# A change to a kernel

A Trainium2 kernel in Tile for eight cores. Each change is traced through the code before it is run; then its result is given, and at the end why.

## The inputs

From the reference program:

~~~python
kernel_name = 'mk_vit_tower_d1_tok_img4096_r4_60071d'
~~~

The reference program's inputs, by name, type and shape, before any split over the cores:

~~~text
x: bfloat16 [16, 128, 64, 2]
L0_tok_log_dt: bfloat16 [128]
L0_tok_B: bfloat16 [128, 64, 2]
L0_tok_inv_A_real: bfloat16 [128, 64]
L0_tok_A_imag: bfloat16 [128, 64]
L0_attn_wq: bfloat16 [4096, 1024]
L0_attn_wk: bfloat16 [1024, 1024]
L0_attn_wv: bfloat16 [1024, 1024]
L0_attn_wo: bfloat16 [1024, 4096]
L0_ffn_W: bfloat16 [1024, 1024]
L0_ffn_bias: bfloat16 [1024]
L0_ffn_A: bfloat16 [16, 16, 1024]
L0_ffn_Bf: bfloat16 [16, 1024, 16]
L0_ffn_coeffs: bfloat16 [16]
L0_ffn_scales: bfloat16 [16]
~~~

## The kernel

This version passes the check below.

~~~python
import math
from contextlib import ExitStack
import numpy as np
from concourse import mybir
from concourse.libnrt import CoreAddress
from concourse.replica_groups import get_dma_mask_from_physical, logical_to_physical_core_id
F32 = mybir.dt.float32
BF = mybir.dt.bfloat16
I32 = mybir.dt.int32
I16 = mybir.dt.int16
ACT = mybir.ActivationFunctionType
ALU = mybir.AluOpType
AX = mybir.AxisListType
ET = mybir.EngineType
R8 = ("core_a", "core_b", "hbm")
GROUPS = [list(range(8))]
MAGIC = 12582912.0
TURN = 4294967296.0
NK = 18
def input_shard_spec():
    return {
        "x": (None, R8, None, None),
        "L0_tok_log_dt": (R8,),
        "L0_tok_B": (R8, None, None),
        "L0_tok_inv_A_real": (R8, None),
        "L0_tok_A_imag": (R8, None),
        "L0_attn_wq": (R8, None),
        "L0_attn_wk": (R8, None),
        "L0_attn_wv": (R8, None),
        "L0_attn_wo": (R8, None),
        "L0_ffn_W": (R8, None),
        "L0_ffn_Bf": (None, R8, None),
    }
def _to_rank0(arm):
    rank = arm.logical % 8
    phys = [logical_to_physical_core_id(arm.logical - rank + r, arm.node_id_4) for r in range(8)]
    masks = [get_dma_mask_from_physical(p, phys[0]) for p in phys]
    return rank, CoreAddress.from_physical(phys[0]), masks
def _consts():
    p = np.arange(128)
    im = p >= 64
    inv = 1.0 / 10000.0 ** (np.arange(0, 128, 2, dtype=np.float64) / 128)
    ang = np.arange(128)[None, :] * inv[p % 64][:, None]
    f = np.zeros((128, 256), np.float32)
    f[:, 0:128] = np.cos(ang).T
    f[:, 128:256] = (np.sin(ang) * np.where(p < 64, -1.0, 1.0)[:, None]).T
    m = np.where(np.arange(128)[None, :] <= p[:, None], 0.0, -1e30).astype(np.float32)
    def q(t):
        return np.int64(t * TURN).astype(np.uint32).view(np.int32)
    k = np.concatenate([128 * np.arange(8), 128 * np.arange(8), [1, 1]])
    c = np.zeros((128, 76), np.int32)
    c[:, 0:7] = np.arange(7)
    c[:, 7:25] = k
    c[:, 25:33] = q(0.25)
    c[:64, 41] = q(0.25)
    c[64:, 42] = q(0.75)
    c[:, 43] = np.where(im, q(0.5), q(0.25)) + (2 << 16)
    g = c.view(np.float32)
    g[:, 44:62] = np.concatenate([128.0 * np.arange(8), [4, 8, 16, 32, 64, 96], np.arange(4)])
    g[:, 70] = np.where(im, 0.0, -1.0)
    g[:, 71] = np.where(im, 1.0, 0.0)
    g[:, 72] = 1e-5
    g[:, 73] = 1.0
    g[:, 74] = -0.5
    return f, c, m
def kernel(tc, ins, outs):
    nc = tc.nc
    ctx = ExitStack()
    V, S, G, T = nc.vector, nc.scalar, nc.gpsimd, nc.tensor
    out = outs[0]
    cf_np, ci_np, cm_np = _consts()
    cf_d = nc.inline_tensor(cf_np, name="cst_f")
    ci_d = nc.inline_tensor(ci_np, name="cst_i")
    with tc.sbuf_pool(name="const", bufs=1) as cp, tc.sbuf_pool(
        name="work", bufs=2
    ) as wp, tc.sbuf_pool(name="nat", bufs=7) as np_, tc.psum_pool(name="mm", bufs=4) as pmm, tc.psum_pool(
        name="sc", bufs=2
    ) as psc, tc.psum_pool(name="tr", bufs=2) as ptr:
        cf = cp.tile([128, 256], F32, name="cf")
        cb = cp.tile([128, 256], BF, name="cb")
        ci = cp.tile([128, 76], I32, name="ci")
        cif = ci[:].bitcast(F32)
        ident = cb[:, 0:128]
        ones = cb[:, 128:256]
        eps = cif[:, 72:73]
        cmask = cp.tile([128, 128], F32, name="cmask")
        wv_all = cp.tile([128, 8, 8, 128], BF, name="wv_all")
        wk_all = cp.tile([128, 8, 8, 128], BF, name="wk_all")
        wq_all = [cp.tile([128, 8, 8, 128], BF, name=f"wq_all{j}") for j in range(4)]
        wo_all = [cp.tile([128, 8, 8, 128], BF, name="wo_all0")]
        xT = cp.tile([128, 8, 2, 8, 16], BF, name="xT")
        shared = [wv_all, wk_all, *wq_all, *wo_all, xT]
        bias_b = cp.tile([128, 1024], BF, name="bias_b")
        early = tc.sbuf_pool(name="early", bufs=1)
        ep = early.__enter__()
        ctx.enter_context(tc.manual_schedule(engines={ET.PE, ET.Activation, ET.DVE, ET.Pool, ET.SP}))
        ld_b = ep.tile([128, 16], BF, name="ld_b")
        prm_b = ep.tile([16, 4, 2, 64], BF, name="prm_b")
        xn = ep.tile([128, 2, 128], BF, name="xn")
        nat = {}
        def load_nat(name, ap, eng=nc.sync):
            if name not in nat:
                nat[name] = np_.tile([128, 1024], BF, name="nat")
            eng.dma_start(out=nat[name][:], in_=ap)
        for name in ("wv", "wk"):
            nat[name] = np_.tile([128, 1024], BF, name="nat")
        def load_a(i, nm, eng):
            eng.dma_start(out=prm_b[:, i], in_=ins[nm][:, :].unsqueeze(1).to_broadcast([16, 2, 64]))
        nc.sync.dma_start(out=ld_b[:], in_=ins["L0_tok_log_dt"][:].partition_broadcast(128))
        V.memset(ident, 0.0)
        G.affine_select(
            out=ident, in_=ident, compare_op=ALU.not_equal, fill=1.0, base=0, pattern=[[-1, 128]], channel_multiplier=1
        )
        V.memset(ones, 1.0 / 1024)
        load_a(1, "L0_tok_A_imag", nc.sync)
        load_a(0, "L0_tok_inv_A_real", nc.sync)
        nc.sync.dma_start(out=ci[:], in_=ci_d[:, :])
        load_nat("wk", ins["L0_attn_wk"][:, :])
        nc.sync.dma_start(
            out=prm_b[:, 2:4].rearrange("h a b n -> h (a b n)").rearrange("h (a f) -> h a f", a=2),
            in_=ins["L0_tok_B"][:, :, :].rearrange("h n r -> h (n r)").unsqueeze(1).to_broadcast([16, 2, 128]),
        )
        xrow = ins["x"][:, :, :, :].rearrange("c h n r -> (c h) (n r)").rearrange("(t p) f -> p t f", p=128)
        for t in range(2):
            nc.sync.dma_start(out=xn[:, t], in_=xrow[:, t])
        load_nat("wv", ins["L0_attn_wv"][:, :])
        for j in range(4):
            load_nat(f"wq{j}", ins["L0_attn_wq"][j * 128 : (j + 1) * 128, :])
        for j in range(4):
            load_nat(f"wo{j}", ins["L0_attn_wo"][:, j * 1024 : (j + 1) * 1024])
        snds = {}
        wkp = []
        msum = ep.tile([128, 128], BF, name="msum")
        def centre_sum(name):
            dst = snds[name] = np_.tile([128, 1024], BF, name="snd")
            nm = snds[name + "m"] = wp.tile([128, 1], F32, name="nmean")
            S.activation(dst[:], nat[name][:], ACT.Copy, scale=-1.0 / 1024, accum_out=nm[:])
        def centre(name, eng=V):
            w = nat[name]
            eng.tensor_scalar(w[:], w[:], snds[name + "m"][:], None, op0=ALU.add)
        def flip(name, pool=ptr):
            p = snds[name + "p"] = pool.tile([128, 1024], BF, name={ptr: "tr", pmm: "mm", psc: "sc"}[pool])
            for a in range(8):
                T.transpose(p[:, a * 128 : (a + 1) * 128], nat[name][:, a * 128 : (a + 1) * 128], ident)
        def sum_wk():
            p = snds["wks"] = ptr.tile([128, 128], F32, name="tr")
            for a in range(8):
                T.matmul(
                    p[:], lhsT=nat["wk"][:, a * 128 : (a + 1) * 128], rhs=ident, start=a == 0, stop=a == 7
                )
        def flip_wk():
            for q in range(2):
                p = pmm.tile([128, 512], F32, name="mm")
                for i in range(4):
                    a = q * 4 + i
                    o = p[:, i * 128 : (i + 1) * 128]
                    T.matmul(o, lhsT=nat["wk"][:, a * 128 : (a + 1) * 128], rhs=ident, start=True, stop=False)
                    T.matmul(o, lhsT=ones, rhs=msum[:], start=False, stop=True)
                wkp.append(p)
        def evict_wk(q):
            S.activation(snds["wk"][:, q * 512 : (q + 1) * 512], wkp[q][:], ACT.Copy)
        def send_part(name, dst, k, a0, a1):
            d = dst[:, :, a0:a1]
            inc = cc1.remote_dma_broadcast_einops(
                d.rearrange("p r a o -> p r (a o)"), snds[name][:, a0 * 128 : a1 * 128], remote_sem=cc1.sems[k],
                repeat="R p f -> S p R f",
            )
            cc1.wait_inc(cc1.sems[k], inc, acquire=[d])
        def evict(name, eng):
            if name in ("wo1", "wo2", "wo3"):
                snds[name] = nat[name]
            elif name not in snds:
                snds[name] = np_.tile([128, 1024], BF, name="snd")
            p = snds.pop(name + "p")
            if eng is V:
                V.tensor_copy(snds[name][:], p[:])
            else:
                S.activation(snds[name][:], p[:], ACT.Copy)
        def ag(cc, k, dst, src):
            inc = cc.remote_dma_broadcast_einops(
                dst[:].rearrange("p r a o -> p r (a o)"), src[:], remote_sem=cc.sems[k], repeat="R p f -> S p R f"
            )
            cc.wait_inc(cc.sems[k], inc, acquire=[dst[:]])
        cm1 = tc.collective(replica_groups=GROUPS, shared_outs=[t[:] for t in shared], sems=11)
        cc1 = cm1.__enter__()
        sem_of = {"wq0": 3, "wq1": 4, "wq2": 5, "wq3": 6, "wo0": 7}
        dst_of = {"wo0": wo_all[0]}
        dst_of.update({f"wq{j}": wq_all[j] for j in range(4)})
        def send1(name):
            ag(cc1, sem_of[name], dst_of[name], snds.pop(name))
        sm = ep.tile([128, 24, 16], F32, name="sm")
        def s_(i, n=1):
            return sm[:, i] if n == 1 else sm[:, i : i + n]
        dt = s_(0)
        S.activation(dt, ld_b[:], ACT.Exp)
        pt = psc.tile([128, 512], F32, name="sc")
        pb = pmm.tile([128, 512], F32, name="mm")
        def spread(o, lhsT):
            T.matmul(o, lhsT=lhsT, rhs=ident[0:16, 0:16], start=True, stop=True)
        pa_ = ptr.tile([128, 512], F32, name="tr")
        for k, p in ((1, pa_), (0, pt)):
            spread(p[:, 0:16], prm_b[:, k].rearrange("h a n -> h (a n)"))
        bri = prm_b[:, 2:4].rearrange("h a b n -> h (a b n)").rearrange("h (m r) -> h m r", r=2)
        for i, r in enumerate((0, 1, 0)):
            spread(pb[:, i * 16 : (i + 1) * 16], bri[:, :, r])
        ar, prm, t0, t1 = s_(1), s_(2, 4), s_(6), s_(7)
        ai = s_(2)
        Fi = ep.tile([128, 16], I32, name="Fi")
        S.activation(ar, pt[:, 0:16], ACT.Exp)
        V.scalar_tensor_tensor(t0, in0=pa_[:, 0:16], scalar=TURN / (2 * math.pi), in1=dt, op0=ALU.mult, op1=ALU.mult)
        V.tensor_scalar(t1, t0, MAGIC * TURN, MAGIC * TURN, op0=ALU.add, op1=ALU.subtract)
        V.tensor_tensor(Fi[:], t0, t1, op=ALU.subtract)
        S.activation(ai, pa_[:, 0:16], ACT.Copy)
        dar = s_(8)
        V.scalar_tensor_tensor(dar, in0=ar, scalar=-1.0, in1=dt, op0=ALU.mult, op1=ALU.mult)
        sum_wk()
        xri = ep.tile([128, 2, 16, 16, 2], BF, name="xri")
        px = psc.tile([128, 512], F32, name="sc")
        for u in range(2):
            for t in range(2):
                for r in range(2):
                    T.matmul(
                        px[u * 64 : (u + 1) * 64, (r * 2 + t) * 128 : (r * 2 + t + 1) * 128],
                        lhsT=xn[:, t].rearrange("p (m r) -> p m r", r=2)[:, :, r],
                        rhs=ident,
                        start=True,
                        stop=True,
                    )
        FK = ep.tile([128, 7, 16], I32, name="FK")
        pa = ep.tile([128, NK, 16], I32, name="pa")
        qg = ep.tile([128, 18, 16], F32, name="qg")
        qa, ge = qg[:, 0:8], qg[:, 8:14]
        mf = ep.tile([128, 16, 32], F32, name="mf", tag="dm")
        G.tensor_tensor(
            qg[:], dar.unsqueeze(1).to_broadcast([128, 18, 16]),
            cif[:, 44:62].unsqueeze(2).to_broadcast([128, 18, 16]), op=ALU.mult,
        )
        S.activation(mf[:, :, 0:4].rearrange("p h k -> p k h"), qg[:, 14:18], ACT.Exp)
        S.activation(qg[:, 0:14], qg[:, 0:14], ACT.Exp)
        G.tensor_tensor(
            pa[:, 8:16], Fi[:].unsqueeze(1).to_broadcast([128, 8, 16]),
            ci[:, 7:15].unsqueeze(2).to_broadcast([128, 8, 16]), op=ALU.mult,
        )
        G.tensor_tensor(
            pa[:, 16:18], Fi[:].unsqueeze(1).to_broadcast([128, 2, 16]),
            ci[:, 41:43].unsqueeze(2).to_broadcast([128, 2, 16]), op=ALU.add,
        )
        G.tensor_tensor(
            pa[:, 0:8], pa[:, 8:16], ci[:, 25:26].unsqueeze(2).to_broadcast([128, 8, 16]), op=ALU.add
        )
        sq, hs_, ri, pab = s_(9, 2), s_(11), s_(12), s_(13, 2)
        al, be, al2 = s_(15), s_(16), s_(17)
        pcd = s_(18, 2)
        side = [
            lambda: V.tensor_tensor(sq, s_(1, 2), s_(1, 2), op=ALU.mult),
            lambda: V.tensor_tensor(hs_, s_(9), s_(10), op=ALU.add),
            lambda: V.reciprocal(ri, hs_),
            lambda: V.scalar_tensor_tensor(
                sq, in0=s_(1, 2), scalar=2.0, in1=ri.unsqueeze(1).to_broadcast([128, 2, 16]), op0=ALU.mult, op1=ALU.mult
            ),
            lambda: V.tensor_tensor(pab, sq, pb[:, 0:32].rearrange("p (a h) -> p a h", a=2), op=ALU.mult),
            lambda: V.tensor_tensor(pcd, sq, pb[:, 16:48].rearrange("p (a h) -> p a h", a=2), op=ALU.mult),
            lambda: V.tensor_tensor(al, s_(14), s_(13), op=ALU.subtract),
            lambda: V.tensor_tensor(be, s_(18), s_(19), op=ALU.add),
            lambda: V.tensor_copy(al2, al),
        ]
        SIDE = [side[0:1], side[1:2], side[2:3], side[3:4], side[4:5], side[5:7], []]
        FH = ep.tile([128, 7, 16], I16, name="FH")
        ph = ep.tile([128, 128, 8], I32, name="ph")
        ph16 = ph[:].bitcast(I16)
        F32H = FH[:].bitcast(I32)
        V.tensor_copy(FH[:, 0], Fi[:].bitcast(I16).rearrange("p (h t) -> p h t", t=2)[:, :, 1])
        V.tensor_copy(ph16[:, 0], ci[:].bitcast(I16)[:, 87:88].to_broadcast([128, 16]))
        V.tensor_tensor(
            FK[:], Fi[:].unsqueeze(1).to_broadcast([128, 7, 16]),
            ci[:, 0:7].unsqueeze(2).to_broadcast([128, 7, 16]), op=ALU.logical_shift_left,
        )
        for e in range(7):
            k = 1 << e
            V.tensor_tensor(
                ph[:, k : 2 * k], ph[:, 0:k], F32H[:, e].unsqueeze(1).to_broadcast([128, k, 8]), op=ALU.add,
            )
            if e == 0:
                V.tensor_copy(FH[:, 1:7], FK[:, 1:7].bitcast(I16).rearrange("p e (h t) -> p e h t", t=2)[:, :, :, 1])
            for f in SIDE[e]:
                f()
        mb = ep.tile([128, 16, 128], BF, name="mb")
        def grow(e):
            k = 4 << e
            G.tensor_tensor(
                mf[:, :, k : 2 * k], mf[:, :, 0:k], ge[:, e].unsqueeze(2).to_broadcast([128, 16, k]), op=ALU.mult,
            )
        def grow3(hs):
            n = hs.stop - hs.start
            G.tensor_tensor(
                mb[:, hs, 32:128].rearrange("p h (j k) -> p h j k", j=3),
                mf[:, hs].unsqueeze(2).to_broadcast([128, n, 3, 32]),
                ge[:, 3:6, hs].rearrange("p j h -> p h j").unsqueeze(3).to_broadcast([128, n, 3, 32]),
                op=ALU.mult,
            )
        SC = 2 * math.pi / TURN * (1 - 2.0**-22)
        zs = ep.tile([128, NK, 16], F32, name="zs")
        vb = ep.tile([128, 16, 128], BF, name="vb")
        S.activation(zs[:], pa[:], ACT.Sin, scale=SC)
        snds["wk"] = np_.tile([128, 1024], BF, name="snd")
        S.activation(msum[:], snds["wks"][:], ACT.Copy, scale=-1.0)
        def sine(hs):
            S.activation(
                vb[:, hs].rearrange("p h b -> p b h"), ph16[:, :, hs], ACT.Sin, scale=SC * 65536
            )
        sine(slice(0, 8))
        for r in range(2):
            S.activation(
                xri[:, r].rearrange("p h c t -> p c h t"),
                px[:, r * 256 : (r + 1) * 256]
                .rearrange("p (c h) -> p c h", c=16)
                .unsqueeze(3)
                .to_broadcast([128, 16, 16, 2]),
                ACT.Copy,
            )
        zb = ep.tile([128, 2, 8, 16], BF, name="zb")
        for e in range(3):
            grow(e)
            if e == 1:
                G.tensor_tensor(zb[:, 1], zs[:, 8:16], qa, op=ALU.mult)
        X = zs[:, 16:18]
        V.tensor_tensor(X, X, mf[:, :, 1].unsqueeze(1).to_broadcast([128, 2, 16]), op=ALU.mult)
        for f in side[7:]:
            f()
        V.tensor_tensor(zb[:, 0], zs[:, 0:8], qa, op=ALU.mult)
        V.tensor_tensor(X, X, cif[:, 70:72].unsqueeze(2).to_broadcast([128, 2, 16]), op=ALU.add)
        sb = ep.tile([128, 3, 16], BF, name="sb")
        xa, xb = s_(9, 2), s_(11, 2)
        V.tensor_tensor(xb, X, s_(16, 2), op=ALU.mult)
        V.tensor_tensor(xa, X, s_(15, 2), op=ALU.mult)
        V.tensor_tensor(sb[:, 1], s_(11), s_(12), op=ALU.subtract)
        V.tensor_tensor(
            sb[:, 0:3:2], s_(9).unsqueeze(1).to_broadcast([128, 2, 16]), s_(10).unsqueeze(1).to_broadcast([128, 2, 16]),
            op=ALU.add,
        )
        flip("wv", pmm)
        flip_wk()
        flip("wq0", pmm)
        flip("wq1")
        flip("wq2")
        evict_wk(0)
        grow3(slice(0, 8))
        send_part("wk", wk_all, 0, 0, 2)
        grow3(slice(8, 16))
        S.activation(mb[:, :, 0:32], mf[:], ACT.Copy)
        sine(slice(8, 16))
        evict_wk(1)
        wa = ep.tile([128, 4, 8, 16], BF, name="wa")
        for k in range(2):
            V.tensor_tensor(
                wa[:, 2 * k : 2 * k + 2], sb[:, k : k + 2].unsqueeze(2).to_broadcast([128, 2, 8, 16]), zb[:], op=ALU.mult
            )
        Wb = ep.tile([128, 2, 16, 8], BF, name="Wb")
        V.tensor_tensor(Wb[:, 0].rearrange("p h a -> p a h"), wa[:, 0], wa[:, 1], op=ALU.add)
        V.tensor_tensor(Wb[:, 1].rearrange("p h a -> p a h"), wa[:, 2], wa[:, 3], op=ALU.subtract)
        P = ep.tile([128, 2, 16, 16, 8], BF, name="P")
        def product(hs, rs=(0, 1)):
            n = hs.stop - hs.start
            for r in rs:
                V.tensor_tensor(
                    P[:, r, hs].rearrange("p h c a -> p (h c a)"),
                    xri[:, r, hs].rearrange("p h c t -> p (h c) t").unsqueeze(2).to_broadcast([128, n * 16, 4, 2]),
                    Wb[:, r, hs].unsqueeze(2).to_broadcast([128, n, 16, 8]),
                    op=ALU.mult,
                )
        def decay(hs, eng):
            eng.tensor_tensor(vb[:, hs], vb[:, hs], mb[:, hs], op=ALU.mult)
        xs = ep.tile([128, 16, 8, 16], BF, name="xs", tag="dm")
        def kernel_mm(h0, n, pool=pmm):
            pk = pool.tile([128, 512], F32, name="mm" if pool is pmm else "sc")
            for i in range(n):
                h = h0 + i
                for r in range(2):
                    T.matmul(
                        pk[:, i * 128 : (i + 1) * 128],
                        lhsT=vb[:, h, :],
                        rhs=P[:, r, h].rearrange("p c a -> p (c a)"),
                        start=r == 0,
                        stop=r == 1,
                    )
            return pk
        def kernel_out(h0, n, pk, eng):
            o = xs[:, :, :, h0 : h0 + n]
            i_ = pk[:, 0 : n * 128].rearrange("p (h c a) -> p c a h", h=n, a=8)
            if eng is V:
                V.tensor_copy(o, i_)
            else:
                S.activation(o, i_, ACT.Copy)
        decay(slice(11, 14), G)
        product(slice(0, 8))
        decay(slice(0, 8), V)
        product(slice(8, 12))
        decay(slice(8, 11), V)
        product(slice(12, 16))
        decay(slice(14, 16), V)
        flip("wq3", pmm)
        sets = ((0, 4, psc, S), (4, 4, psc, S), (8, 3, pmm, S), (11, 3, psc, V), (14, 2, psc, S))
        pk = [kernel_mm(h0, n, pool) for h0, n, pool, _ in sets]
        for (h0, n, _, e), p in zip(sets, pk):
            kernel_out(h0, n, p, e)
        inc = cc1.remote_dma_broadcast_einops(
            xT[:].rearrange("p r c a h -> p r (c a h)"),
            xs[:].rearrange("p (s c) a h -> p s (c a h)", s=8),
            remote_sem=cc1.sems[1],
            rearrange="R p s f -> s p R f",
        )
        cc1.wait_inc(cc1.sems[1], inc, acquire=[xT[:]])
        send_part("wk", wk_all, 9, 2, 4)
        send_part("wk", wk_all, 8, 4, 8)
        V.memset(cf[:, 0:1], 0.0)
        nc.sync.dma_start(out=cf[:], in_=cf_d[:, :])
        flip("wo0", psc)
        flip("wo1", psc)
        flip("wo2", pmm)
        flip("wo3")
        for nm in ("wq0", "wq1", "wq2", "wq3"):
            evict(nm, V)
        for nm in ("wv", "wo2", "wo0", "wo3"):
            evict(nm, S)
        send_part("wv", wv_all, 2, 0, 4)
        send_part("wv", wv_all, 10, 4, 8)
        send1("wq0")
        early.__exit__(None, None, None)
        late = tc.sbuf_pool(name="late", bufs=1)
        lp = late.__enter__()
        lw = ctx.enter_context(tc.sbuf_pool(name="latew", bufs=2))
        l3 = ctx.enter_context(tc.sbuf_pool(name="late3", bufs=3))
        A_n = lp.tile([128, 2, 1024], BF, name="A_n")
        nc.sync.dma_start(out=A_n[:], in_=ins["L0_ffn_A"][:, :, :].rearrange("(t e) r d -> (e r) t d", t=2))
        load_nat("ww", ins["L0_ffn_W"][:, :])
        nc.sync.dma_start(out=cmask[:], in_=nc.inline_tensor(cm_np, name="cst_m")[:, :])
        nc.sync.dma_start(out=bias_b[:], in_=ins["L0_ffn_bias"][:].partition_broadcast(128))
        Bf_n = lp.tile([128, 16, 16], BF, name="Bf_n")
        nc.sync.dma_start(out=Bf_n[:], in_=ins["L0_ffn_Bf"][:, :, :].rearrange("e o r -> o e r"))
        wer = lp.tile([128, 4], BF, name="wer")
        for t in range(2):
            for i, nm in enumerate(("L0_ffn_coeffs", "L0_ffn_scales")):
                nc.sync.dma_start(
                    out=wer[:, 2 * i + t : 2 * i + t + 1],
                    in_=ins[nm][8 * t : 8 * t + 8].unsqueeze(1).to_broadcast([8, 16]).unsqueeze(2),
                )
        xc = cp.tile([128, 8, 2, 8, 16], BF, name="xc")
        xcf = xc[:].rearrange("p a c r h -> p a (c r h)")
        xsq = lp.tile([128, 2, 8, 128], BF, name="xsq")
        xsum = lp.tile([128, 2, 256], BF, name="xsum")
        Vt = cp.tile([128, 2, 1024], BF, name="Vt")
        x4 = Vt[:, 0, :].rearrange("p (a t) -> p a t", a=4)
        for c in range(2):
            v = [xT[:, :, c, 4 * k : 4 * k + 4, :].rearrange("p r a h -> p a r h") for k in range(2)]
            V.tensor_tensor(
                x4[:, :, c * 128 : (c + 1) * 128].rearrange("p a (r h) -> p a r h", r=8), v[0], v[1], op=ALU.add
            )
        V.tensor_tensor(x4[:, 0:2], x4[:, 0:2], x4[:, 2:4], op=ALU.add)
        V.tensor_tensor(xsum[:, 0], x4[:, 0], x4[:, 1], op=ALU.add)
        evict("wo1", V)
        cosr = cp.tile([128, 2, 128], F32, name="cosr")
        sinr = cp.tile([128, 2, 128], BF, name="sinr")
        cos2 = cosr[:].rearrange("p c s -> p (c s)").unsqueeze(1).to_broadcast([128, 2, 256])
        sin2 = sinr[:].rearrange("p c s -> p (c s)").unsqueeze(1).to_broadcast([128, 2, 256])
        def two(ap):
            return ap.rearrange("p (k t) -> p k t", k=2)
        def project(w, g0):
            p = pmm.tile([128, 512], F32, name="mm")
            for i in range(2):
                for a in range(8):
                    T.matmul(
                        p[:, i * 256 : (i + 1) * 256],
                        lhsT=w[:, g0 + i, a, :],
                        rhs=xcf[:, a, :],
                        start=a == 0,
                        stop=a == 7,
                    )
            return p
        def rope(dst, p):
            rope2(dst, p, rope1(p))
        def rope1(p):
            qs = lw.tile([128, 512], BF, name="qs")
            S.activation(qs[0:64, :], p[64:128, :], ACT.Copy)
            S.activation(qs[64:128, :], p[0:64, :], ACT.Copy)
            return qs
        def rope2(dst, p, qs):
            m1 = lw.tile([128, 512], BF, name="m1")
            V.tensor_tensor(two(m1[:]), two(p[:]), cos2, op=ALU.mult)
            V.tensor_tensor(two(qs[:]), two(qs[:]), sin2, op=ALU.mult)
            G.tensor_tensor(dst, qs[:], m1[:], op=ALU.add)
        Kt = cp.tile([128, 8, 256], BF, name="Kt")
        def kdst(g):
            return Kt[:, g : g + 2, :].rearrange("p g t -> p (g t)")
        PARTS = ((0, 2), (2, 4), (4, 8))
        def keys(i, q, mid=lambda: None):
            if q == 0:
                pk.append(pmm.tile([128, 512], F32, name="mm"))
            for k in range(2):
                for a in range(*PARTS[q]):
                    T.matmul(
                        pk[i][:, k * 256 : (k + 1) * 256],
                        lhsT=wk_all[:, 2 * i + k, a, :],
                        rhs=xT[:, :, :, a, :].rearrange("p r c h -> p c r h"),
                        start=a + k == 0,
                        stop=a == 7 and k == 1,
                    )
                if k == 0:
                    mid()
        pk = []
        keys(0, 0)
        keys(1, 0)
        keys(2, 0)
        keys(3, 0)
        pst = psc.tile([128, 512], F32, name="sc")
        T.matmul(pst[:, 0:256], lhsT=ones, rhs=xsum[:, 0], start=True, stop=True)
        meanb = lp.tile([128, 2, 128], BF, name="meanb")
        S.activation(meanb[:].rearrange("p c t -> p (c t)"), pst[:, 0:256], ACT.Copy)
        for c in range(2):
            V.tensor_tensor(
                xc[:, :, c],
                xT[:, :, c].rearrange("p r a h -> p a r h"),
                meanb[:, c].unsqueeze(1).to_broadcast([128, 8, 128]),
                op=ALU.subtract,
            )
        xcc = [xcf[:, :, c * 128 : (c + 1) * 128] for c in range(2)]
        S.activation(xsq[:, 0], xcc[0], ACT.Square)
        V.tensor_tensor(xsq[:, 1], xcc[1], xcc[1], op=ALU.mult)
        V.tensor_tensor(xsq[:, :, 0:4], xsq[:, :, 0:4], xsq[:, :, 4:8], op=ALU.add)
        V.tensor_tensor(xsq[:, :, 0:2], xsq[:, :, 0:2], xsq[:, :, 2:4], op=ALU.add)
        V.tensor_tensor(xsum[:, 1].rearrange("p (c t) -> p c t", c=2), xsq[:, :, 0], xsq[:, :, 1], op=ALU.add)
        for i in range(4):
            keys(i, 1)
        keys(0, 2)
        keys(1, 2)
        pvar = psc.tile([128, 512], F32, name="sc")
        def variance():
            for c in range(2):
                T.matmul(
                    pvar[:, c : c + 1], lhsT=xsum[:, 1, c * 128 : (c + 1) * 128], rhs=ones[:, 0:1], start=True,
                    stop=True,
                )
        keys(2, 2, variance)
        rT = cp.tile([128, 2], F32, name="rT")
        V.tensor_scalar(rT[:], pvar[:, 0:2], 1e-5, None, op0=ALU.add)
        G.tensor_tensor(rT[:], rT[:], cif[:, 74:75].to_broadcast([128, 2]), op=ALU.pow)
        diag = lp.tile([128, 2, 128], F32, name="diag")
        for c in range(2):
            V.tensor_scalar(diag[:, c], ident, rT[:, c : c + 1], None, op0=ALU.mult)
        ptab = psc.tile([128, 512], F32, name="sc")
        def tables():
            for i in range(2):
                for c in range(2):
                    T.matmul(
                        ptab[:, (2 * i + c) * 128 : (2 * i + c + 1) * 128], lhsT=cf[:, i * 128 : (i + 1) * 128],
                        rhs=diag[:, c], start=True, stop=True,
                    )
        keys(3, 2)
        tables()
        qk = [rope1(pk[0])]
        S.activation(wp.tile([128, 1], F32, name="warm")[:], eps, ACT.Exp)
        V.tensor_copy(cosr[:].rearrange("p c s -> p (c s)"), ptab[:, 0:256])
        S.activation(sinr[:].rearrange("p c s -> p (c s)"), ptab[:, 256:512], ACT.Copy)
        qk.append(rope1(pk[1]))
        rope2(kdst(0), pk[0], qk[0])
        rope2(kdst(2), pk[1], qk[1])
        send1("wq1")
        for i in (2, 3):
            rope(kdst(2 * i), pk[i])
        send1("wq2")
        send1("wq3")
        def lora_centre(t):
            nm = wp.tile([128, 1], F32, name="nmean")
            S.activation(xsq[:, 0].rearrange("p a t -> p (a t)"), A_n[:, t], ACT.Copy, scale=-1.0 / 1024, accum_out=nm[:])
            V.tensor_scalar(A_n[:, t], A_n[:, t], nm[:], None, op0=ALU.add)
        pv_ = {}
        for half in range(2):
            for c in range(2):
                for q in range(2):
                    if half == 0:
                        pv_[c, q] = psc.tile([128, 512], F32, name="sc") if c else ptr.tile([128, 512], F32, name="tr")
                    p = pv_[c, q]
                    for a in range(half * 4, half * 4 + 4):
                        T.matmul(
                            p[:],
                            lhsT=xcf[:, a, c * 128 : (c + 1) * 128],
                            rhs=wv_all[:, q * 4 : q * 4 + 4, a, :],
                            start=a == 0,
                            stop=a == 7,
                        )
                    if half:
                        o = Vt[:, c, q * 512 : (q + 1) * 512]
                        if q:
                            V.tensor_scalar(o, p[:], rT[:, c : c + 1], None, op0=ALU.mult)
                        else:
                            S.activation(o, p[:], ACT.Copy, scale=rT[:, c : c + 1])
                        if c + q == 1:
                            lora_centre(c)
        centre_sum("ww")
        centre("ww")
        attnT = lp.tile([128, 8, 4, 256], BF, name="attnT")
        scl = 1.0 / math.sqrt(128.0)
        units = [(j, g) for j in range(4) for g in (0, 2, 4, 6)]
        N = len(units)
        pq, Qs, PR, SU, PT, PO = {}, {}, {}, {}, {}, {}
        def proj(u):
            j, g = units[u]
            pq[u] = project(wq_all[j], g)
        def rope_a(u):
            pq[u] = pq[u], rope1(pq[u])
        def rope_b(u):
            Qs[u] = l3.tile([128, 512], BF, name="Q")
            rope2(Qs[u][:], *pq.pop(u))
        def ropeq(u):
            Qs[u] = l3.tile([128, 512], BF, name="Q")
            rope(Qs[u][:], pq.pop(u))
        def blk(i, c):
            return slice(i * 256 + c * 128, i * 256 + c * 128 + 128)
        IC = [(i, c) for i in range(2) for c in range(2)]
        def scores(u):
            j, g = units[u]
            ps = psc.tile([128, 512], F32, name="sc")
            Q = Qs.pop(u)
            for i, c in IC:
                T.matmul(
                    ps[:, blk(i, c)],
                    lhsT=Q[:, blk(i, c)],
                    rhs=Kt[:, g + i, c * 128 : (c + 1) * 128],
                    start=True,
                    stop=True,
                )
            return ps
        def softmax(u, ps):
            s = lw.tile([128, 512], F32, name="s")
            mx = l3.tile([128, 4], F32, name="mx")
            pr = l3.tile([128, 512], BF, name="pr")
            su = l3.tile([128, 4], F32, name="su")
            for n, (i, c) in enumerate(IC):
                V.tensor_tensor_reduce(
                    out=s[:, blk(i, c)],
                    in0=ps[:, blk(i, c)],
                    in1=cmask[:],
                    scale=-scl,
                    scalar=3.0e38,
                    op0=ALU.add,
                    op1=ALU.min,
                    accum_out=mx[:, n : n + 1],
                )
            for n, (i, c) in enumerate(IC):
                S.activation(
                    pr[:, blk(i, c)], s[:, blk(i, c)], ACT.Exp, scale=-1.0, bias=mx[:, n : n + 1],
                    accum_out=su[:, n : n + 1],
                )
            PR[u], SU[u] = pr, su
        def normalise(u):
            su = SU.pop(u)
            V.reciprocal(su[:], su[:])
            b = PR[u][:].rearrange("p (n k) -> p n k", n=4)
            G.tensor_tensor(b, b, su[:].unsqueeze(2).to_broadcast([128, 4, 128]), op=ALU.mult)
        def transpose(u):
            pT = ptr.tile([128, 1024], BF, name="tr")
            pr = PR.pop(u)
            for i, c in IC:
                T.transpose(pT[:, blk(i, c)], pr[:, blk(i, c)], ident)
            PT[u] = lw.tile([128, 512], BF, name="prT")
            V.tensor_copy(PT[u][:], pT[:, 0:512])
        def pv(u):
            j, g = units[u]
            po = psc.tile([128, 512], F32, name="sc")
            pT = PT.pop(u)
            for i, c in IC:
                T.matmul(
                    po[:, blk(i, c)],
                    lhsT=Vt[:, c, (g + i) * 128 : (g + i + 1) * 128],
                    rhs=pT[:, blk(i, c)],
                    start=True,
                    stop=True,
                )
            PO[u] = po
        def out_copy(u):
            j, g = units[u]
            if u % 2:
                V.tensor_copy(attnT[:, g : g + 2, j, :], two(PO.pop(u)[:]))
            else:
                S.activation(attnT[:, g : g + 2, j, :], two(PO.pop(u)[:]), ACT.Copy)
        cc3 = {}
        def open2():
            for j in (1, 2, 3):
                tag = ("wv_all", "wk_all", "wq_all0")[j - 1]
                wo_all.append(cp.tile([128, 8, 8, 128], BF, name=f"wo_all{j}", tag=tag))
            cc3["ww"] = cp.tile([128, 8, 8, 128], BF, name="ww_all", tag="wq_all1")
            cc3["cm"] = tc.collective(
                replica_groups=GROUPS, shared_outs=[*(t[:] for t in wo_all[1:]), cc3["ww"][:]], sems=4
            )
            cc3["cc"] = cc3["cm"].__enter__()
        def wo_piece(j):
            ag(cc3["cc"], j - 1, wo_all[j], snds.pop(f"wo{j}"))
        BwT = lp.tile([128, 2, 128], BF, name="BwT")
        wern = lp.tile([128, 2], F32, name="wern")
        def lora():
            V.tensor_tensor(wern[:], wer[:, 0:2], wer[:, 2:4], op=ALU.mult)
            p = ptr.tile([128, 1024], BF, name="tr")
            for t in range(2):
                T.transpose(
                    p[:, t * 128 : (t + 1) * 128], Bf_n[:, 8 * t : 8 * t + 8, :].rearrange("o e r -> o (e r)"), ident
                )
            for t in range(2):
                V.tensor_scalar(
                    BwT[:, t, :], p[:, t * 128 : (t + 1) * 128], wern[:, t : t + 1], None, op0=ALU.mult
                )
        def ww_piece(q):
            s_ww = snds["ww"]
            p = ptr.tile([128, 512], F32, name="tr")
            for i in range(4):
                a = q * 4 + i
                o = p[:, i * 128 : (i + 1) * 128]
                T.matmul(o, lhsT=nat["ww"][:, a * 128 : (a + 1) * 128], rhs=ident, start=True, stop=False)
                for t in range(2):
                    T.matmul(o, lhsT=A_n[:, t, a * 128 : (a + 1) * 128], rhs=BwT[:, t, :], start=False, stop=t == 1)
            V.tensor_copy(s_ww[:, q * 512 : (q + 1) * 512], p[:])
            if q:
                ag(cc3["cc"], 3, cc3["ww"], s_ww)
                cc3["cm"].__exit__(None, None, None)
        pw = {}
        CH = [(jj, g) for jj in range(4) for g in range(8)]
        def wo_cols(q):
            return (q * 4, 4) if q < 2 else (q * 2, 2)
        def wo_mm(c, q, n):
            b, k = wo_cols(q)
            if n == 0:
                pw[c, q] = pmm.tile([128, 512], F32, name="mm")
            jj, g = CH[n]
            for i in range(k):
                T.matmul(
                    pw[c, q][:, i * 128 : (i + 1) * 128],
                    lhsT=wo_all[g // 2][:, b + i, (g % 2) * 4 + jj, :],
                    rhs=attnT[:, g, jj, c * 128 : (c + 1) * 128],
                    start=n + i == 0,
                    stop=n == 31 and i == k - 1,
                )
        early_wo = [(0, q, n) for q in range(2) for n in range(24)]
        def fill(k):
            for _ in range(min(k, len(early_wo))):
                wo_mm(*early_wo.pop(0))
        proj(0)
        proj(1)
        ropeq(0)
        send1("wo0")
        cm1.__exit__(None, None, None)
        proj(2)
        ropeq(1)
        for u in range(N + 3):
            if u < N:
                ps = scores(u)
            if 0 <= u - 3 < N and u % 2:
                out_copy(u - 3)
            if 0 <= u - 1 < N:
                normalise(u - 1)
            if u + 2 < N:
                rope_a(u + 2)
            if u < N:
                softmax(u, ps)
            if 0 <= u - 2 < N:
                transpose(u - 2)
            if 0 <= u - 3 < N and u % 2 == 0:
                out_copy(u - 3)
            if u + 2 < N:
                rope_b(u + 2)
            if u + 3 < N:
                proj(u + 3)
            else:
                fill(8 if u < N else 12)
            if u == 6:
                open2()
                wo_piece(1)
            elif u == 7:
                wo_piece(2)
            elif u == 9:
                wo_piece(3)
            elif u == 8:
                lora()
            elif u in (10, 11):
                ww_piece(u - 10)
            if 0 <= u - 2 < N:
                pv(u - 2)
        ww_all = cc3["ww"]
        fill(99)
        for q in range(2):
            for n in range(24, 32):
                wo_mm(0, q, n)
        oss = [np_.tile([128, 1024], BF, name="nat")]
        x2a = lp.tile([128, 2, 1024], BF, name="x2a", tag="A_n")
        og = [cp.tile([128, 8, 1024], BF, name=f"og{c}", tag=f"wq_all{c + 2}") for c in range(2)]
        st, rs, h2b = {}, {}, {}
        G.memset(og[1][:], 0.0)
        G.memset(og[0][:, :, 768:1024], 0.0)
        def raw(c, q):
            b, k = wo_cols(q)
            V.tensor_tensor(
                x2a[:, c, b * 128 : (b + k) * 128].rearrange("p (a r h) -> p a r h", a=k, r=8),
                pw[c, q][:, 0 : k * 128].rearrange("p (a r h) -> p a r h", a=k, r=8),
                xT[:, :, c, b : b + k, :].rearrange("p r a h -> p a r h"),
                op=ALU.add,
            )
        def back(c, q):
            b, k = wo_cols(q)
            if q == 0:
                st[c] = wp.tile([128, 2 + c, 6], F32, name=f"st{c}")
                h2b[c] = cp.tile([128, 1024], F32, name=f"h2b{c}", tag=("Kt", "Vt")[c])
            p = ptr.tile([128, 1024], BF, name="tr")
            for i in range(k):
                T.transpose(p[:, i * 128 : (i + 1) * 128], x2a[:, c, (b + i) * 128 : (b + i + 1) * 128], ident)
            V.bn_stats(st[c][:, q - (q > 1), :], p[:, 0 : k * 128])
            return p
        def bias(c, q, p):
            b, k = wo_cols(q)
            b = slice(b * 128, (b + k) * 128)
            V.tensor_tensor(h2b[c][:, b], p[:, 0 : k * 128], bias_b[:, b], op=ALU.add)
        def norm2(c):
            mv = wp.tile([128, 2], F32, name="mv")
            V.bn_aggr(mv[:], st[c][:])
            rs[c] = wp.tile([128, 1], F32, name="rs")
            V.tensor_scalar(rs[c][:], mv[:, 1:2], 1e-5, None, op0=ALU.add)
            G.tensor_tensor(rs[c][:], rs[c][:], cif[:, 74:75], op=ALU.pow)
        def ffn_mm(c, q, n, p, chunks):
            x2T = x2a[:, c].rearrange("p (a t) -> p a t", a=8)
            for a in chunks:
                T.matmul(
                    p[:, 0:n], lhsT=x2T[:, a, :], rhs=ww_all[:, q * n // 128 : (q + 1) * n // 128, a, :],
                    start=a == 0, stop=a == 7,
                )
        def result(c, q, n, p):
            cols = slice(q * n, q * n + n)
            os_ = oss[0][:, cols] if n == 512 or (c, q) == (0, 2) else og[c][:, 0, cols]
            V.scalar_tensor_tensor(
                os_, in0=p[:, 0:n], scalar=rs[c][:], in1=h2b[c][:, cols], op0=ALU.mult, op1=ALU.add
            )
            return os_
        def ffn(c, q, n, pool=psc):
            p = pool.tile([128, 512], F32, name="sc" if pool is psc else "mm")
            ffn_mm(c, q, n, p, range(8))
            return result(c, q, n, p)
        LAST = [(0, 3), (1, 0), (1, 1), (1, 2), (1, 3)]
        with tc.collective(replica_groups=GROUPS, shared_outs=[o[:] for o in og], sems=2 + 2 * len(LAST)) as cc2:
            dst = out[:, :, :].rearrange("(r c) t d -> c t r d", c=2)
            def send(k, c, qs, os_):
                inc = cc2.remote_dma_broadcast_einops(
                    og[c][:, :, qs], os_, remote_sem=cc2.sems[k], repeat="R p f -> S p R f"
                )
                cc2.wait_inc(cc2.sems[k], inc, acquire=[og[c][:, :, qs]])
                nc.sync.dma_start(out=dst[c][:, :, qs], in_=og[c][:, :, qs])
            def cols(q, n=1):
                return slice(q * 256, (q + n) * 256)
            def near_far(masks):
                wide = [r for r in range(1, 8) if masks[r].bit_count() == 16]
                return wide, [r for r in range(1, 8) if r not in wide]
            def send_p2p(which):
                for arm in tc.SwitchCoreId([ET.Pool], n=256):
                    rank, to, masks = _to_rank0(arm)
                    groups = near_far(masks)
                    for i in which:
                        c, q = LAST[i]
                        for k, ranks in enumerate(groups):
                            sem = cc2.sems[2 + 2 * i + k]
                            if rank in ranks:
                                cc2.remote_dma(
                                    og[c][:, rank, cols(q)], og[c][:, 0, cols(q)], remote_sem=sem, pid=to.pnc,
                                    routing_id=to.rid, dma_engine_mask=masks[rank],
                                )
                            elif rank == 0 and ranks:
                                cc2.wait_inc(
                                    sem, sum(masks[r].bit_count() for r in ranks),
                                    acquire=[og[c][:, r, cols(q)] for r in ranks],
                                )
            def store_rows(c, ranks, cs):
                while ranks:
                    n = 1
                    while n < len(ranks) and ranks[n] == ranks[0] + n:
                        n += 1
                    rows = slice(ranks[0], ranks[0] + n)
                    nc.sync.dma_start(out=dst[c][:, rows, cs], in_=og[c][:, rows, cs])
                    ranks = ranks[n:]
            def store_last():
                for arm in tc.SwitchCoreId([ET.SP], n=256):
                    rank, _, masks = _to_rank0(arm)
                    if rank == 0:
                        near, far = near_far(masks)
                        own = [0]
                        for ranks, i in (
                            (own, 0), (near, 0), (own, 1), (far, 0), (near, 1), (own, 2), (near, 2), (far, 1),
                            (own, 3), (near, 3), (far, 2), (own, 4), (near, 4), (far, 3), (far, 4),
                        ):
                            c, q = LAST[i]
                            store_rows(c, ranks, cols(q))
            for q in range(2):
                raw(0, q)
            early_wo.extend((1, 0, n) for n in range(32))
            fill(3)
            b0 = [back(0, 0)]
            fill(4)
            b0.append(back(0, 1))
            norm2(0)
            for q in range(2):
                bias(0, q, b0[q])
            fill(32)
            raw(1, 0)
            early_wo.extend((1, 2, n) for n in range(32))
            send(0, 0, slice(0, 512), ffn(0, 0, 512))
            send(1, 0, cols(2), ffn(0, 2, 256))
            bias(1, 0, back(1, 0))
            fill(32)
            raw(1, 2)
            early_wo.extend((1, 3, n) for n in range(32))
            fill(8)
            bias(1, 2, back(1, 2))
            fill(24)
            raw(1, 3)
            p03 = psc.tile([128, 512], F32, name="sc")
            ffn_mm(0, 3, 256, p03, range(5))
            b3 = back(1, 3)
            ffn_mm(0, 3, 256, p03, range(5, 8))
            result(0, 3, 256, p03)
            send_p2p((0,))
            norm2(1)
            bias(1, 3, b3)
            for q in range(4):
                ffn(1, q, 256, pmm if q > 1 else psc)
            send_p2p((1, 2, 3, 4))
            store_last()
        ctx.close()
        late.__exit__(None, None, None)
~~~

## The check

Each version is built for the chip and then run in the instruction-level simulator with its race detector on. The run must end, and the outputs must be finite and agree with the reference within bounds. A version can fail by a data race, a semaphore race, a deadlock, NaN or inf, wrong values, a read of memory that it has not written, or a refusal by the build. The simulator fills memory that was never written with NaN and refuses most reads of bytes that still belong to an earlier tile. Tile gives a tile its slot at its first write; tiles of one tag take their slots in the order in which the code first writes them, while other ready work may be reordered; a deadlock over slots is found when the kernel is built.

## Change 1, to the kernel above

~~~diff
--- before.py
+++ after.py
@@ -56,7 +56,7 @@
     c[64:, 42] = q(0.75)
     c[:, 43] = np.where(im, q(0.5), q(0.25)) + (2 << 16)
     g = c.view(np.float32)
-    g[:, 44:62] = np.concatenate([128.0 * np.arange(8), [4, 8, 16, 32, 64, 96], np.arange(4)])
+    g[:, 44:54] = np.concatenate([128.0 * np.arange(8), [4, 8]])
     g[:, 70] = np.where(im, 0.0, -1.0)
     g[:, 71] = np.where(im, 1.0, 0.0)
     g[:, 72] = 1e-5
@@ -228,15 +228,18 @@
                     )
         FK = ep.tile([128, 7, 16], I32, name="FK")
         pa = ep.tile([128, NK, 16], I32, name="pa")
-        qg = ep.tile([128, 18, 16], F32, name="qg")
+        qg = ep.tile([128, 14, 16], F32, name="qg")
         qa, ge = qg[:, 0:8], qg[:, 8:14]
         mf = ep.tile([128, 16, 32], F32, name="mf", tag="dm")
         G.tensor_tensor(
-            qg[:], dar.unsqueeze(1).to_broadcast([128, 18, 16]),
-            cif[:, 44:62].unsqueeze(2).to_broadcast([128, 18, 16]), op=ALU.mult,
+            qg[:, 0:10], dar.unsqueeze(1).to_broadcast([128, 10, 16]),
+            cif[:, 44:54].unsqueeze(2).to_broadcast([128, 10, 16]), op=ALU.mult,
         )
-        S.activation(mf[:, :, 0:4].rearrange("p h k -> p k h"), qg[:, 14:18], ACT.Exp)
-        S.activation(qg[:, 0:14], qg[:, 0:14], ACT.Exp)
+        for k in range(4):
+            S.activation(mf[:, :, k], dar, ACT.Exp, scale=float(k))
+        for i, k in enumerate((16, 32, 64, 96)):
+            S.activation(ge[:, 2 + i], dar, ACT.Exp, scale=float(k))
+        S.activation(qg[:, 0:10], qg[:, 0:10], ACT.Exp)
         G.tensor_tensor(
             pa[:, 8:16], Fi[:].unsqueeze(1).to_broadcast([128, 8, 16]),
             ci[:, 7:15].unsqueeze(2).to_broadcast([128, 8, 16]), op=ALU.mult,
@@ -275,11 +278,13 @@
             FK[:], Fi[:].unsqueeze(1).to_broadcast([128, 7, 16]),
             ci[:, 0:7].unsqueeze(2).to_broadcast([128, 7, 16]), op=ALU.logical_shift_left,
         )
-        for e in range(7):
+        def double(e, k0, k1):
             k = 1 << e
             V.tensor_tensor(
-                ph[:, k : 2 * k], ph[:, 0:k], F32H[:, e].unsqueeze(1).to_broadcast([128, k, 8]), op=ALU.add,
-            )
+                ph[:, k + k0 : k + k1], ph[:, k0:k1], F32H[:, e].unsqueeze(1).to_broadcast([128, k1 - k0, 8]), op=ALU.add,
+            )
+        for e in range(7):
+            double(e, 0, min(1 << e, 32))
             if e == 0:
                 V.tensor_copy(FH[:, 1:7], FK[:, 1:7].bitcast(I16).rearrange("p e (h t) -> p e h t", t=2)[:, :, :, 1])
             for f in SIDE[e]:
@@ -304,12 +309,10 @@
         S.activation(zs[:], pa[:], ACT.Sin, scale=SC)
         snds["wk"] = np_.tile([128, 1024], BF, name="snd")
         S.activation(msum[:], snds["wks"][:], ACT.Copy, scale=-1.0)
-        def sine(hs):
-            S.activation(
-                vb[:, hs].rearrange("p h b -> p b h"), ph16[:, :, hs], ACT.Sin, scale=SC * 65536
-            )
-        sine(slice(0, 8))
-        for r in range(2):
+        def sine(k):
+            bs = slice(k * 64, k * 64 + 64)
+            S.activation(vb[:, :, bs], ph16[:, bs].rearrange("p b h -> p h b"), ACT.Sin, scale=SC * 65536)
+        def spread_x(r):
             S.activation(
                 xri[:, r].rearrange("p h c t -> p c h t"),
                 px[:, r * 256 : (r + 1) * 256]
@@ -318,16 +321,19 @@
                 .to_broadcast([128, 16, 16, 2]),
                 ACT.Copy,
             )
+        sine(0)
+        spread_x(0)
         zb = ep.tile([128, 2, 8, 16], BF, name="zb")
         for e in range(3):
             grow(e)
             if e == 1:
-                G.tensor_tensor(zb[:, 1], zs[:, 8:16], qa, op=ALU.mult)
+                z2 = zs[:, 0:16].rearrange("p (z a) h -> p z a h", z=2)
+                G.tensor_tensor(zb[:], z2, qa.unsqueeze(1).to_broadcast([128, 2, 8, 16]), op=ALU.mult)
         X = zs[:, 16:18]
         V.tensor_tensor(X, X, mf[:, :, 1].unsqueeze(1).to_broadcast([128, 2, 16]), op=ALU.mult)
         for f in side[7:]:
             f()
-        V.tensor_tensor(zb[:, 0], zs[:, 0:8], qa, op=ALU.mult)
+        double(6, 32, 64)
         V.tensor_tensor(X, X, cif[:, 70:72].unsqueeze(2).to_broadcast([128, 2, 16]), op=ALU.add)
         sb = ep.tile([128, 3, 16], BF, name="sb")
         xa, xb = s_(9, 2), s_(11, 2)
@@ -338,6 +344,8 @@
             sb[:, 0:3:2], s_(9).unsqueeze(1).to_broadcast([128, 2, 16]), s_(10).unsqueeze(1).to_broadcast([128, 2, 16]),
             op=ALU.add,
         )
+        sine(1)
+        spread_x(1)
         flip("wv", pmm)
         flip_wk()
         flip("wq0", pmm)
@@ -348,7 +356,6 @@
         send_part("wk", wk_all, 0, 0, 2)
         grow3(slice(8, 16))
         S.activation(mb[:, :, 0:32], mf[:], ACT.Copy)
-        sine(slice(8, 16))
         evict_wk(1)
         wa = ep.tile([128, 4, 8, 16], BF, name="wa")
         for k in range(2):
@@ -392,11 +399,13 @@
             else:
                 S.activation(o, i_, ACT.Copy)
         decay(slice(11, 14), G)
-        product(slice(0, 8))
+        product(slice(0, 8), (0,))
+        product(slice(8, 16), (0,))
+        product(slice(0, 8), (1,))
         decay(slice(0, 8), V)
-        product(slice(8, 12))
+        product(slice(8, 12), (1,))
         decay(slice(8, 11), V)
-        product(slice(12, 16))
+        product(slice(12, 16), (1,))
         decay(slice(14, 16), V)
         flip("wq3", pmm)
         sets = ((0, 4, psc, S), (4, 4, psc, S), (8, 3, pmm, S), (11, 3, psc, V), (14, 2, psc, S))
@@ -430,20 +439,6 @@
         lp = late.__enter__()
         lw = ctx.enter_context(tc.sbuf_pool(name="latew", bufs=2))
         l3 = ctx.enter_context(tc.sbuf_pool(name="late3", bufs=3))
-        A_n = lp.tile([128, 2, 1024], BF, name="A_n")
-        nc.sync.dma_start(out=A_n[:], in_=ins["L0_ffn_A"][:, :, :].rearrange("(t e) r d -> (e r) t d", t=2))
-        load_nat("ww", ins["L0_ffn_W"][:, :])
-        nc.sync.dma_start(out=cmask[:], in_=nc.inline_tensor(cm_np, name="cst_m")[:, :])
-        nc.sync.dma_start(out=bias_b[:], in_=ins["L0_ffn_bias"][:].partition_broadcast(128))
-        Bf_n = lp.tile([128, 16, 16], BF, name="Bf_n")
-        nc.sync.dma_start(out=Bf_n[:], in_=ins["L0_ffn_Bf"][:, :, :].rearrange("e o r -> o e r"))
-        wer = lp.tile([128, 4], BF, name="wer")
-        for t in range(2):
-            for i, nm in enumerate(("L0_ffn_coeffs", "L0_ffn_scales")):
-                nc.sync.dma_start(
-                    out=wer[:, 2 * i + t : 2 * i + t + 1],
-                    in_=ins[nm][8 * t : 8 * t + 8].unsqueeze(1).to_broadcast([8, 16]).unsqueeze(2),
-                )
         xc = cp.tile([128, 8, 2, 8, 16], BF, name="xc")
         xcf = xc[:].rearrange("p a c r h -> p a (c r h)")
         xsq = lp.tile([128, 2, 8, 128], BF, name="xsq")
@@ -458,6 +453,24 @@
         V.tensor_tensor(x4[:, 0:2], x4[:, 0:2], x4[:, 2:4], op=ALU.add)
         V.tensor_tensor(xsum[:, 0], x4[:, 0], x4[:, 1], op=ALU.add)
         evict("wo1", V)
+        V.memset(cmask[:, 0:1], 0.0)
+        nc.sync.dma_start(out=cmask[:], in_=nc.inline_tensor(cm_np, name="cst_m")[:, :])
+        load_nat("ww", ins["L0_ffn_W"][:, :])
+        A_n = lp.tile([128, 2, 1024], BF, name="A_n")
+        for t in range(2):
+            nc.sync.dma_start(
+                out=A_n[:, t], in_=ins["L0_ffn_A"][8 * t : 8 * t + 8, :, :].rearrange("e r d -> (e r) d")
+            )
+        nc.sync.dma_start(out=bias_b[:], in_=ins["L0_ffn_bias"][:].partition_broadcast(128))
+        Bf_n = lp.tile([128, 16, 16], BF, name="Bf_n")
+        nc.sync.dma_start(out=Bf_n[:], in_=ins["L0_ffn_Bf"][:, :, :].rearrange("e o r -> o e r"))
+        wer = lp.tile([128, 4], BF, name="wer")
+        for t in range(2):
+            for i, nm in enumerate(("L0_ffn_coeffs", "L0_ffn_scales")):
+                nc.sync.dma_start(
+                    out=wer[:, 2 * i + t : 2 * i + t + 1],
+                    in_=ins[nm][8 * t : 8 * t + 8].unsqueeze(1).to_broadcast([8, 16]).unsqueeze(2),
+                )
         cosr = cp.tile([128, 2, 128], F32, name="cosr")
         sinr = cp.tile([128, 2, 128], BF, name="sinr")
         cos2 = cosr[:].rearrange("p c s -> p (c s)").unsqueeze(1).to_broadcast([128, 2, 256])
@@ -593,8 +606,6 @@
                             V.tensor_scalar(o, p[:], rT[:, c : c + 1], None, op0=ALU.mult)
                         else:
                             S.activation(o, p[:], ACT.Copy, scale=rT[:, c : c + 1])
-                        if c + q == 1:
-                            lora_centre(c)
         centre_sum("ww")
         centre("ww")
         attnT = lp.tile([128, 8, 4, 256], BF, name="attnT")
@@ -744,10 +755,12 @@
         proj(0)
         proj(1)
         ropeq(0)
+        lora_centre(0)
         send1("wo0")
         cm1.__exit__(None, None, None)
         proj(2)
         ropeq(1)
+        lora_centre(1)
         for u in range(N + 3):
             if u < N:
                 ps = scores(u)
~~~

### Trace

1. Hunks in order.
 - `_consts`: columns 44:62 shrink to 44:54.
 - `qg` goes from 18 to 14 rows. The Pool product fills rows 0:10; new `S.activation` calls write `mf[:, :, k]` and `ge[:, 2 + i]`; the closing Exp covers rows 0:10.
 - `double(e, k0, k1)` replaces the doubling body, and the upper half of trip 6 is deferred.
 - `sine` splits by position instead of head; `spread_x(r)` replaces the loop over `r`.
 - `zb` is written by one Pool instruction; `double(6, 32, 64)` stands where V's `zb[:, 0]` stood.
 - `sine(1)` and `spread_x(1)` come before the flips; `sine(slice(8, 16))` goes.
 - `product` is called by `r`.
 - The late loads move below `evict("wo1", V)`, behind a memset of `cmask`; `A_n` loads in two DMAs.
 - `lora_centre(0/1)` moves from the V projection to after `ropeq(0)` and `ropeq(1)`; tag `nmean` is affected.

2. Constants and `qg`. Does every row still have a writer before its reader? Pool writes 0:8 (multipliers 0, 128, ..., 896) and 8:10 (4, 8). Then ScalarE writes `ge[:, 2 + i]` for i = 0..3, which is rows 10, 11, 12, 13, with exp of 16, 32, 64, 96 times `dar`. `qg[:, 0:10]` takes Exp in place. So `ge` holds factors for 4, 8, 16, 32, 64, 96, as before. The in-place Exp excludes rows 10:14, so nothing is exponentiated twice. `grow(0..2)` uses ge 0, 1, 2 and `grow3` uses 3:6. Columns 54:62 are now zero and no remaining line reads them; 70:75 are untouched.

3. `mf[:, :, k]` for k = 0..3 is exp(k·`dar`), shape [128, 16] on both sides. The Trainium skill's ScalarE page gives `func(scale * in + bias)`, so immediate scales 0.0 to 3.0 are what is wanted; k = 0 yields exp(0) = 1 for finite `dar`. `dar` is `s_(8)`; later scratch uses rows 9 to 19, so row 8 is not overwritten. The input now comes from V directly, and V's `dar` needs only `ar` and `dt`, both earlier on ScalarE. No cycle.

4. Doubling. e = 0: `double(0, 0, 1)` writes row 1. e = 3: rows 8:16 from 0:8. e = 5: k = 32, min(32, 32) = 32, rows 32:64. e = 6: k = 64, min(64, 32) = 32, rows 64:96 from 0:32. The deferred call writes rows 96:128 from 32:64 with `F32H[:, 6]`. `FH[:, 1:7]` is filled in trip 0, before trip 1 needs it. All 128 rows are covered with the same addends.

5. Does `sine` read an unfilled row? `sine(0)` reads `ph16[:, 0:64]`, complete after trip 5. `sine(1)` reads 64:128 and is traced after `double(6, 32, 64)`, so the tracked read-after-write makes ScalarE wait for V. Input `[128, 64, 16]` rearranged to `p h b` matches `vb[:, :, bs]`, `[128, 16, 64]`. Between them `vb` is written on all heads and positions, and every `decay` is traced later. The deferred V write, rows 96:128, is disjoint from what `sine(0)` reads.

6. Could `sine(1)`/`spread_x(1)` in their new place stall ScalarE in a ring? Before `double(6, 32, 64)`, V has the `X` product, needing `zs` and `mf` from earlier ScalarE work, and then `be` and `al2`. `be` needs `pcd`, from `pb` on PE, long issued. None wants `evict_wk`. `spread_x(1)` reads `px`, whose matmuls precede. On PE, `flip("wv")`, `flip_wk` twice and `flip("wq0")` take mm slots 2, 3, 4 and then `pb`'s slot, released by V's `side` reads. `flip_wk` needs `msum`, earlier on ScalarE. The kernel tiles that reuse `px`'s sc slot come after `flip("wq3")`; that slot frees at `spread_x(1)`, which needs nothing from there. The waits run one way.

7. `zb`. `z2` is `zs[:, 0:16]` as [128, 2, 8, 16], z = 0 being rows 0:8 and z = 1 rows 8:16; `qa` repeats over z. Both halves equal the old pair. All operands are SBUF, which Pool may touch. `qa` is post-Exp because ScalarE's Exp of rows 0:10 is traced earlier. `wa` on V reads `zb` later and gets a tracked wait. Pool's wait on `zs` has no dependence on later Pool work.

8. `product`. r = 0: heads 0:8 and 8:16. r = 1: 0:8, 8:12, 12:16. Every (r, head) is written once. The widest call has n = 8, so 8·16·4·2 = 1024 elements against 8·16·8 = 1024. `xri[:, 0]` comes from `spread_x(0)` and `xri[:, 1]` from `spread_x(1)`, both traced before. `kernel_mm` follows all of them.

9. Late loads. `V.memset(cmask[:, 0:1], 0.0)` precedes the DMA that rewrites all of `cmask`, a tracked write-after-write; it holds SP until V passes `evict("wo1", V)`. V there needs `xT` and the PE's `flip("wo1")`, neither waiting on SP's held loads. `ww` is the eleventh nat tile: first writes run wk, wv, wq0, wq1, wq2, wq3, wo0, then wo1 on wk's slot, wo2 on wv's, wo3 on wq0's, ww on wq1's. wq1 was transposed long before, so the load can start. `A_n[:, t]` takes [8, 16, 1024] flattened to [128, 1024]; row e·16 + r of half t is expert 8t + e, the same as `(t e) r d -> (e r) t d`. The pool tag `A_n` is still first written before `x2a`.

10. Readers of the moved loads: `centre_sum("ww")`, `centre("ww")`, `lora_centre`, `softmax` (cmask), `lora`, `ww_piece`, `bias`. All are traced after the DMAs. The names `A_n`, `Bf_n` and `wer` are bound before the functions run.

11. `nmean` has two slots. Old first writes: lora 0, lora 1, ww. New: ww, lora 0, lora 1. Lora 1 reuses ww's slot; its last reader is V's `centre("ww")`, traced before `proj(0)`, so it frees without lora 1. The snd tile for ww is the eighth, reusing wk's, whose sends are long issued on the earlier collective.

12. Is `lora_centre` still in time, and is its scratch free? It writes `xsq[:, 0]`, last read by V for `xsum[:, 1]` before the variance. `A_n` is adjusted on V in place and first used by the matmuls of `ww_piece` at u = 10. Lora 1 sits before the loop. ScalarE's wait on `A_n` depends on SP only, and SP on nothing in the attention loop.

13. Weighing. No step left a reader without a writer, a changed coefficient, or a ring of waits. The riskiest new access is `sine(1)` over rows 64:128, half of them from the deferred V instruction; `double(6, 32, 64)` traced ahead of `sine(1)` closes it. The other candidate, SP held by the memset, closes because what V waits for, remote data and PE among it, needs none of SP's held loads. The residue is build behaviour over late slots, where the lines show no conflict. The forecast is a pass.

Verdict before the run: it passes the check (chance of passing: 84 in 100).

### Result

The version passed the check.

## Why change 1 passed

A near version read memory that it had not written, or went out of bounds:

~~~text
concourse.bass_interp.WorkerFailure: Worker process crashed during simulation: 1 (exit code 1), 2 (exit code 1), 3 (exit code 1), 4 (exit code 1), 5 (exit code 1), 6 (exit code 1), 7 (exit code 1), 8 (exit code 1)
Worker 1 raised RuntimeError: Attempt to read data for sbuf tensor ph_223 (id: 41) accessed memory that's partially uninitialized
(The other workers' errors are in this exception's `raised`, and on stderr.)
~~~

From that version to this one:

~~~diff
--- before.py
+++ after.py
@@ -324,6 +324,4 @@
         sine(0)
         spread_x(0)
-        sine(1)
-        spread_x(1)
         zb = ep.tile([128, 2, 8, 16], BF, name="zb")
         for e in range(3):
@@ -347,4 +345,6 @@
             op=ALU.add,
         )
+        sine(1)
+        spread_x(1)
         flip("wv", pmm)
         flip_wk()
~~~

The easiest place to break is the deferred quarter of the phase table. `double(e, 0, min(1 << e, 32))` leaves `ph` rows 0:96 written after trip 6. Rows 96:128 come only from `double(6, 32, 64)`, further down on V. `sine(1)` reads `ph16[:, 64:128]`, so 32 of its 64 rows depend on that call.

In this version `sine(1)` stands after the call and after the `sb` writes, so the dependency tracker sees write before read and makes ScalarE wait for V. `sine(0)` reads rows 0:64, complete after trip 5.

The near version had `sine(1)` and `spread_x(1)` directly behind `spread_x(0)`, above `double(6, 32, 64)`. A read traced before the write gets no wait for it; the write is instead ordered behind the read. The simulator stopped with `ph_223` "partially uninitialized", which fits rows 64:96 written and 96:128 not; the message gives no rows. The two hunks move only these two calls, and `spread_x(1)` reads `px`, not `ph`.

The deciding rule, that dependencies follow the order in which accesses are traced, comes from Tile's tracking of access history; the message confirms its effect here. The kernel before the change filled all 128 rows in its loop before any `sine`.

On a chip. No chip run of this version is shown, and a pass in the simulator leaves that open.

The trace in hindsight. The forecast was right. Step 5, resting on the row count of step 4, decided it: `sine(1)` is "traced after `double(6, 32, 64)`", the very order that the near version breaks. Step 13 also named this as the riskiest access. Recounted: rows 64:96 come from trip 6 and 96:128 from the deferred call; `ge` rows 10 to 13; `ww` the eleventh `nat` tile; `nmean` order `ww`, lora 0, lora 1. The pairing in step 9 of each late `nat` tile with one earlier tile's slot assumes a strict rotation that no printed line states; the step needs only that an earlier `nat` tile has been released by then, which the early flips on PE provide. The pass settles, for the simulator, the doubt left in step 13 over "build behaviour over late slots". No step rested on left-out lines.

To carry over. When part of a table's fill is deferred and its reader is split, list the rows each read covers and check that the last instruction writing them is traced before that read, because a read traced first gets no wait for the later write.
